# A change to a kernel

A Trainium2 kernel in Tile for eight cores. Each change is traced through the code before it is run; then its result is given, and at the end why.

## The inputs

From the reference program:

~~~python
kernel_name = 'mk_macaron_d1_jaxref_r8_f149ac'
_drawn_inputs = setup_float32
def setup_float32(seed: int=0):
    np.random.seed(seed)
    _w = jnp.asarray
    def _L0_attn_setup():
        import jax, jax.numpy as jnp
        import numpy as np
        H = 512
        D = H // 4
        key = jax.random.key(0)
        k1, k2, k3, k4, k5 = jax.random.split(key, 5)
        x = jax.random.normal(k1, (4, 512, H), dtype=jnp.float32)
        s_in = 1.0 / np.sqrt(H)
        Wqkv = jax.random.normal(k2, (H, 3 * D), dtype=jnp.float32) * s_in
        bqkv = jax.random.normal(k3, (3 * D,), dtype=jnp.float32) * 0.01
        Wo = jax.random.normal(k4, (D, H), dtype=jnp.float32) * (1.0 / np.sqrt(D))
        bo = jax.random.normal(k5, (H,), dtype=jnp.float32) * 0.01
        return {'x': x, 'Wqkv': Wqkv, 'bqkv': bqkv, 'Wo': Wo, 'bo': bo}
    _L0_attn_in = _L0_attn_setup()
    def _L0_ffn_setup():
        import jax, jax.numpy as jnp
        import numpy as np
        TOP_K = 2
        key = jax.random.key(0)
        k0, k1, k2 = jax.random.split(key, 3)
        B, S, D, H, E = (4, 256, 512, 512, 8)
        sc = 1.0 / np.sqrt(D).astype(np.float32)
        x = jax.random.normal(k0, (B, S, D), dtype=jnp.float32)
        W_gate = jax.random.normal(k1, (D, E), dtype=jnp.float32) * sc
        b_gate = jnp.zeros((E,), dtype=jnp.float32)
        W_e = jax.random.normal(k2, (E, D, H), dtype=jnp.float32) * sc
        b_e = jnp.zeros((E, H), dtype=jnp.float32)
        return {'x': x, 'W_gate': W_gate, 'b_gate': b_gate, 'W_e': W_e, 'b_e': b_e}
    _L0_ffn_in = _L0_ffn_setup()
    _d = {'L0_attn_x': _L0_attn_in['x'], 'L0_attn_Wqkv': _L0_attn_in['Wqkv'], 'L0_attn_bqkv': _L0_attn_in['bqkv'], 'L0_attn_Wo': _L0_attn_in['Wo'], 'L0_attn_bo': _L0_attn_in['bo'], 'L0_ffn_W_gate': _L0_ffn_in['W_gate'], 'L0_ffn_b_gate': _L0_ffn_in['b_gate'], 'L0_ffn_W_e': _L0_ffn_in['W_e'], 'L0_ffn_b_e': _L0_ffn_in['b_e']}
    _x0 = _d['L0_attn_x']
    _d['L0_attn_x'] = jax.random.normal(jax.random.fold_in(jax.random.key(0), 1), (4, 256, 512), dtype=_x0.dtype)
    del _x0
    return _d
def setup_float32(seed=0):
    import zlib
    import numpy as np
    out = dict(_drawn_inputs(seed))
    spreads = {'L0_ffn_b_gate': (0.0, 0.1), 'L0_ffn_b_e': (0.0, 0.1)}
    factors = {'L0_attn_bqkv': 2.964, 'L0_attn_bo': 4.171}
    for name, (base, spread) in spreads.items():
        noise = np.random.default_rng([zlib.crc32(name.encode()), seed]).standard_normal(out[name].shape)
        drawn = base * np.exp(spread * noise) if base else spread * noise
        out[name] = jnp.asarray(drawn.astype(out[name].dtype))
    for name, factor in factors.items():
        out[name] = (out[name] * factor).astype(out[name].dtype)
    return out
def setup_inputs():
    return {k: jnp.asarray(v).astype(jnp.bfloat16) for k, v in setup_float32(0).items()}
~~~

## The kernel

This version passes the check below.

~~~python
import concourse.tile as tile
import concourse.bass as bass
from concourse import mybir
from concourse.masks import make_identity
from concourse.libnrt import PhysicalAddress, get_dma_mask_from_physical, logical_to_physical_core_id
BF = mybir.dt.bfloat16
F32 = mybir.dt.float32
AF = mybir.ActivationFunctionType
OP = mybir.AluOpType
AX = mybir.AxisListType
ENG = mybir.EngineType
EPS = 1e-5
PIECES = ((0, 256), (256, 512))
H = 512
QSCALE = 1.0 / (128.0 ** 0.5)
def input_shard_spec():
    return {"L0_attn_x": (("core_a", "core_b"), None, None)}
def phys_of(arm, r):
    lg = arm.logical - arm.logical % 8 + r
    return logical_to_physical_core_id(lg % 128, arm.node_id_4)
def kernel(tc, ins, outs):
    nc = tc.nc
    x = ins["L0_attn_x"]
    we = ins["L0_ffn_W_e"]
    be = ins["L0_ffn_b_e"]
    wg = ins["L0_ffn_W_gate"]
    bg = ins["L0_ffn_b_gate"]
    wqkv = ins["L0_attn_Wqkv"]
    bqkv = ins["L0_attn_bqkv"]
    wo = ins["L0_attn_Wo"]
    bo = ins["L0_attn_bo"]
    out = outs[0].rearrange("b (h p) f -> p (b h) f", p=128)
    def after(dma, inst):
        tc.add_manual_dep(dma.ins, inst.ins.name,
                          mybir.DependencyInfo(mybir.DependencyClass.Sync, mybir.DependencyReason.DATA),
                          reason="keep the DMA engines free for the exchange")
    with tc.sbuf_pool(name="sb", bufs=1) as sb, \
         tc.sbuf_pool(name="rb", bufs=6) as rb, \
         tc.psum_pool(name="pf", bufs=5) as pf, \
         tc.psum_pool(name="pt", bufs=2) as pt, \
         tc.psum_pool(name="pd", bufs=1) as pd, \
         tc.manual_schedule(engines={ENG.PE, ENG.DVE, ENG.Activation, ENG.SP, ENG.Pool}):
        xall = sb.tile([128, 2, 512], BF, name="xall")
        nc.sync.dma_start(out=xall[:, 0], in_=x[0, 0:128])
        nc.sync.dma_start(out=xall[:, 1], in_=x[0, 128:256])
        ones = sb.tile([128, 512], BF, name="ones")
        nc.vector.memset(ones[:], 1.0)
        par_ac = nc.scalar.snap(nc.scalar.partition_id() % 2)
        par_dv = nc.vector.snap(nc.vector.partition_id() % 2)
        W = [sb.tile([128, 4, 512], BF, name=f"W{e}") for e in range(8)]
        def wsrc(par, j):
            src = par * 4 + j if j < 4 else (j - 4) + 4 - par * 4
            return we[bass.ds(src, 1)].rearrange("o (k p) h -> p (o k) h", p=128)
        wgs = sb.tile([128, 4, 8], BF, name="wgs")
        nc.sync.dma_start(out=wgs[:], in_=wg.rearrange("(k p) e -> p k e", p=128), allow_slow_non_contiguous=True)
        bgb = sb.tile([128, 8], BF, name="bgb")
        nc.sync.dma_start(out=bgb[:], in_=bg.rearrange("(o e) -> o e", o=1).to_broadcast([128, 8]))
        w0 = wsrc(par_ac, 0)
        nc.scalar.dma_start(out=W[0][:, 0:2], in_=w0[:, 0:2])
        nc.scalar.dma_start(out=W[0][:, 2:4], in_=w0[:, 2:4])
        tbl = sb.tile([128, 1], F32, name="tbl")
        nc.scalar.activation(tbl[:], ones[:, 0:1], AF.Exp)
        par_sp = nc.sync.snap(nc.sync.partition_id() % 2)
        nc.sync.dma_start(out=W[1][:], in_=wsrc(par_sp, 1))
        br1 = sb.tile([128, 2, 512], BF, name="br1")
        br2 = sb.tile([128, 2, 512], BF, name="br2")
        nc.sync.dma_start(out=br1[32:128:32, 0, :], in_=be[bass.ds(par_sp * 4, 3)])
        nc.sync.dma_start(out=br1[0:1, :, :], in_=be[bass.ds(par_sp * 4, 4)][0:4:3].rearrange("(o g) f -> o g f", o=1))
        nc.sync.dma_start(out=W[2][:], in_=wsrc(par_sp, 2))
        nc.sync.dma_start(out=br1[32:128:32, 1, :], in_=be[bass.ds(par_sp * 4 + 1, 3)])
        wos = sb.tile([128, 512], BF, name="wos")
        nc.sync.dma_start(out=wos[:], in_=wo[:, :])
        w3 = wsrc(par_sp, 3)
        nc.sync.dma_start(out=W[3][:, 0:2], in_=w3[:, 0:2])
        nc.sync.dma_start(out=W[3][:, 2:4], in_=w3[:, 2:4])
        bor = sb.tile([1, 512], BF, name="bor")
        nc.sync.dma_start(out=bor[:], in_=bo.rearrange("(o f) -> o f", o=1))
        bq = sb.tile([128, 3], BF, name="bq")
        nc.sync.dma_start(out=bq[:], in_=bqkv.rearrange("(j p) -> p j", p=128), allow_slow_non_contiguous=True)
        wq = sb.tile([128, 4, 384], BF, name="wq")
        nc.sync.dma_start(out=wq[:], in_=wqkv.rearrange("(k p) f -> p k f", p=128))
        for g in range(2):
            nc.sync.dma_start(out=br2[0:128:32, g, :], in_=be[bass.ds(par_sp * 4 if g == 0 else 4 - par_sp * 4, 4)])
        nc.sync.dma_start(out=W[4][:], in_=wsrc(par_sp, 4))
        ident = sb.tile([128, 128], BF, name="ident")
        make_identity(nc, ident[:])
        cst = sb.tile([128, 2], F32, name="cst")
        nc.gpsimd.memset(cst[:, 0:1], -0.5)
        nc.gpsimd.memset(cst[:, 1:2], 0.5)
        bg4 = sb.tile([128, 8], BF, name="bg4")
        nc.gpsimd.tensor_scalar(bg4[:], bgb[:], 0.25, None, OP.mult)
        recv = sb.tile([128, 512], BF, name="recv")
        kv = sb.tile([128, 2, 128], BF, name="kv")
        kvr = sb.tile([128, 2, 128], BF, name="kvr")
        gat = [sb.tile([128, 8, b - a], BF, name=f"gat{a}") for a, b in PIECES]
        y_part = sb.tile([128, 512], BF, name="y_part")
        dmy = pd.tile([128, 512], F32, name="dmy", tag="dmy")
        def warm(n, N=512):
            for i in range(n):
                nc.tensor.matmul(dmy[:, 0:N], lhsT=ones[:, 0:128], rhs=ones[:, 0:N], start=True, stop=True)
        def stats(src, tag):
            st = sb.tile([128, 6], F32, name=f"st{tag}")
            mv = sb.tile([128, 2], F32, name=f"mv{tag}")
            nc.vector.bn_stats(st[:], src)
            nc.vector.bn_aggr(mv[:], st[:])
            return mv
        def center(src, mv, tag):
            xc = sb.tile([128, 512], BF, name=f"xc{tag}")
            for h in range(2):
                nc.vector.tensor_scalar(xc[:, 256 * h:256 * h + 256], src[:, 256 * h:256 * h + 256], mv[:, 0:1], None, OP.subtract)
            return xc
        def powers(ss, eps, n, tag):
            v0 = sb.tile([128, 1], F32, name=f"v0{tag}")
            v1 = sb.tile([128, 1], F32, name=f"v1{tag}")
            rs = sb.tile([128, n], F32, name=f"rs{tag}")
            nc.gpsimd.tensor_scalar(v0[:], ss[:, 0:1], round(eps / EPS) / H, eps, OP.mult, OP.add)
            nc.gpsimd.tensor_scalar(v1[:], ss[:, 1:2], round(eps / EPS) / H, v0[:], OP.mult, OP.add)
            nc.gpsimd.tensor_tensor(rs[:], v1[:].to_broadcast([128, n]), cst[:, 0:n], OP.pow)
            return rs
        def transpose_pe(xc):
            tps = []
            for h in range(2):
                tp = pt.tile([128, 2, 128], BF, name="tp")
                for k in range(2):
                    c = 128 * (2 * h + k)
                    nc.tensor.transpose(tp[:, k], xc[:, c:c + 128], ident[:])
                tps.append(tp)
            return tps
        def evac_T(tps, tag, engines):
            t = [sb.tile([128, 2, 128], BF, name=f"xT{tag}_{h}") for h in range(2)]
            for h in range(2):
                if engines[h] == "v":
                    nc.vector.tensor_copy(t[h][:], tps[h][:])
                else:
                    nc.scalar.copy(t[h][:], tps[h][:])
            return t
        def diag(col, f, tag):
            dg = sb.tile([128, 128], BF, name=f"dg{tag}")
            nc.vector.tensor_scalar(dg[:], ident[:], col, f, OP.mult, OP.mult)
            return dg
        def spread_pe(dg):
            bp = pt.tile([128, 128], F32, name="bp", tag="tp")
            nc.tensor.matmul(bp[:], lhsT=ones[:, 0:128], rhs=dg[:], start=True, stop=True)
            return bp
        def gate_pe(xT):
            lp = pt.tile([128, 8], F32, name="lp", tag="tp")
            for k in range(4):
                nc.tensor.matmul(lp[:], lhsT=xT[k // 2][:, k % 2], rhs=wgs[:, k], start=(k == 0), stop=(k == 3))
            return lp
        def gate_mask(lp, rs, tag):
            lg = sb.tile([128, 8], F32, name=f"lg{tag}")
            nc.vector.scalar_tensor_tensor(lg[:], bg4[:], rs[:, 1:2], lp[:], OP.mult, OP.add)
            m8 = sb.tile([128, 8], F32, name=f"m8{tag}")
            nc.vector.max(m8[:], lg[:])
            nc.vector.memset(m8[:, 2:8], 3.0e38)
            mr = sb.tile([128, 8], F32, name=f"mr{tag}")
            nc.vector.match_replace(mr[:], m8[:], lg[:], -3.0e38)
            mk = sb.tile([128, 8], F32, name=f"mk{tag}")
            for g in range(2):
                if g == 1 and tag != "c":
                    continue
                off = par_dv * 4 if g == 0 else 4 - par_dv * 4
                nc.vector.tensor_scalar(mk[:, 4 * g:4 * g + 4], mr[:, bass.ds(off, 4)], -1.0e38, rs[:, 0:1], OP.is_le, OP.mult)
            return mk
        xsrc = {s: xall[:, bass.ds(par_dv if s == 0 else 1 - par_dv, 1), :].rearrange("p o f -> p (o f)") for s in (0, 1)}
        mv, xc, rs, xT, mk, sT = {}, {}, {}, {}, {}, {}
        def pre(s):
            mv[s] = stats(xsrc[s], s)
            ve = sb.tile([128, 1], F32, name=f"ve{s}")
            rs[s] = sb.tile([128, 2], F32, name=f"rs{s}")
            nc.gpsimd.tensor_scalar(ve[:], mv[s][:, 1:2], 16.0, 16.0 * EPS, OP.mult, OP.add)
            nc.gpsimd.tensor_tensor(rs[s][:], ve[:].to_broadcast([128, 2]), cst[:, 0:2], OP.pow)
            xc[s] = center(xsrc[s], mv[s], s)
        units = [(0, 1), (0, 0), (1, 1), (2, 1), (3, 1), (1, 0), (2, 0), (3, 0)]
        psu, done = {}, {}
        def bank(u):
            if u not in psu:
                psu[u] = pf.tile([128, 512], F32, name="ps")
            return psu[u]
        def main1(u, ks=range(4)):
            e, s = units[u]
            o = bank(u)
            for k in ks:
                done[u] = done.get(u, 0) + 1
                nc.tensor.matmul(o[:], lhsT=xT[s][k // 2][:, k % 2], rhs=W[e][:, k], start=(done[u] == 1), stop=(done[u] == 5))
        def bias1(us):
            for u in us:
                e, s = units[u]
                i = u % 4
                o = bank(u)
                done[u] = done.get(u, 0) + 1
                nc.tensor.matmul(o[:], lhsT=sT[s][32 * i:32 * i + 1, :], rhs=br1[32 * i:32 * i + 1, u // 4, :], start=(done[u] == 1), stop=(done[u] == 5))
        xr = sb.tile([128, 512], F32, name="xr")
        yacc = sb.tile([128, 512], F32, name="yacc")
        sx = sb.tile([128, 1], F32, name="sx")
        sr = sb.tile([128, 1], F32, name="sr")
        r7 = sb.tile([128, 512], BF, name="r7")
        def evac1(u):
            e, s = units[u]
            if u == 0:
                nc.scalar.activation(yacc[:], psu[u][:], AF.Relu, scale=mk[s][:, e:e + 1])
                return
            if u == 7:
                nc.scalar.activation(r7[:], psu[u][:], AF.Relu, scale=mk[s][:, e:e + 1], accum_out=sr[:])
                return
            r = rb.tile([128, 512], BF, name="r")
            nc.scalar.activation(r[:], psu[u][:], AF.Relu, scale=mk[s][:, e:e + 1])
            if s == 1:
                nc.vector.tensor_tensor(y_part[:] if u == 4 else yacc[:], yacc[:], r[:], OP.add)
            else:
                nc.vector.tensor_tensor(xr[:], xsrc[0] if u == 1 else xr[:], r[:], OP.add)
        def sT_make(dg, tag):
            bp = spread_pe(dg)
            t = sb.tile([128, 128], BF, name=f"sT{tag}")
            nc.scalar.copy(t[:], bp[:])
            return t
        warm(8)
        pre(1)
        tps1 = transpose_pe(xc[1])
        pre(0)
        xT[1] = evac_T(tps1, 1, "aa")
        dg1 = diag(rs[1][:, 1:2], 0.25, 1)
        main1(0)
        tps0 = transpose_pe(xc[0])
        xT[0] = evac_T(tps0, 0, "va")
        main1(2)
        sT[1] = sT_make(dg1, 1)
        lp1 = gate_pe(xT[1])
        dg0 = diag(rs[0][:, 1:2], 0.25, 0)
        mk[1] = gate_mask(lp1, rs[1], 1)
        main1(1)
        sT[0] = sT_make(dg0, 0)
        lp0 = gate_pe(xT[0])
        mk[0] = gate_mask(lp0, rs[0], 0)
        main1(3, (0, 1))
        bias1([0, 1, 2, 3])
        main1(3, (2, 3))
        swo = sb.tile([128, 1], F32, name="swo")
        wosc = sb.tile([128, 512], BF, name="wosc")
        nc.scalar.activation(wosc[:], wos[:], AF.Copy, accum_out=swo[:])
        wom = sb.tile([128, 1], F32, name="wom")
        nc.gpsimd.tensor_scalar(wom[:], swo[:], 1.0 / H, None, OP.mult)
        womb = sb.tile([128, 1], BF, name="womb")
        nc.gpsimd.tensor_copy(womb[:], wom[:])
        nc.gpsimd.tensor_scalar(wosc[:], wos[:], wom[:], None, OP.subtract)
        for u in (0, 2, 3, 1):
            evac1(u)
        main1(4)
        main1(5, (0, 1))
        bias1([4, 5, 6, 7])
        main1(5, (2, 3))
        evac1(4)
        evac1(5)
        main1(6)
        main1(7)
        rcs = sb.tile([128, 512], F32, name="rcs")
        src_ = sb.tile([128, 1], F32, name="srcs")
        with tc.collective(replica_groups=[list(range(8))], shared_outs=[recv[:], kvr[:]] + [g[:] for g in gat], sems=3 + len(PIECES)) as cc:
            def pair_send(dst, src, sem):
                for arm in tc.SwitchCoreId([ENG.Pool], n=128):
                    pdst = phys_of(arm, (arm.logical % 8) ^ 1)
                    pa = PhysicalAddress.from_phys(pdst)
                    mask = get_dma_mask_from_physical(arm.pa.phys, pdst)
                    cc.remote_dma(dst, src, remote_sem=cc.sems[sem], pid=pa.pnc, routing_id=pa.rid, dma_engine_mask=mask)
                    cc.wait_inc(cc.sems[sem], bin(mask).count("1"), acquire=[dst])
            pair_send(recv[:], y_part[:], 0)
            bqf = sb.tile([128, 3], F32, name="bqf")
            nc.gpsimd.tensor_copy(bqf[:], bq[:])
            bvb = sb.tile([128, 128], BF, name="bvb")
            nc.gpsimd.tensor_scalar(bvb[:], ones[:, 0:128], bqf[:, 2:3], None, OP.mult)
            bqb = sb.tile([128, 128], BF, name="bqb")
            nc.gpsimd.tensor_scalar(bqb[:], ones[:, 0:128], bqf[:, 0:1], QSCALE, OP.mult, OP.mult)
            rc = pf.tile([128, 512], F32, name="rc", tag="ps")
            nc.tensor.matmul(rc[:], lhsT=bvb[:], rhs=wos[:], start=True, stop=False)
            nc.tensor.matmul(rc[:], lhsT=ones[0:1, 0:128], rhs=bor[:], start=False, stop=True)
            evac1(6)
            x1add = nc.vector.scalar_tensor_tensor(xr[:], xr[:], 1.0, recv[:], OP.mult, OP.add, accum_out=sx[:])
            after(nc.sync.dma_start(out=W[5][:], in_=wsrc(par_sp, 5)), x1add)
            evac1(7)
            nc.scalar.activation(rcs[:], rc[:], AF.Copy, accum_out=src_[:])
            warm(5)
            m1 = sb.tile([128, 1], F32, name="m1")
            nc.vector.tensor_scalar(m1[:], sr[:], sx[:], 1.0 / H, OP.add, OP.mult)
            xcb = sb.tile([128, 512], BF, name="xcb")
            junk = sb.tile([128, 512], BF, name="junk")
            ss1 = sb.tile([128, 2], F32, name="ss1")
            for h in range(2):
                cs = slice(256 * h, 256 * h + 256)
                nc.vector.scalar_tensor_tensor(xcb[:, cs], xr[:, cs], m1[:], r7[:, cs], OP.subtract, OP.add)
                nc.scalar.activation(junk[:, cs], xcb[:, cs], AF.Square, accum_out=ss1[:, h:h + 1])
            rsb = powers(ss1, EPS, 1, "b")
            tps = transpose_pe(xcb)
            x2T = evac_T(tps, "b", "vv")
            kvp = pf.tile([128, 2, 128], F32, name="kvp", tag="ps")
            qp = pf.tile([128, 128], F32, name="qp", tag="ps")
            kvw = sb.tile([128, 2, 128], F32, name="kvw")
            qw = sb.tile([128, 128], F32, name="qw")
            for o, c in ((kvp[:, 0], 128), (kvp[:, 1], 256), (qp[:], 0)):
                for k in range(4):
                    nc.tensor.matmul(o, lhsT=wq[:, k, c:c + 128], rhs=x2T[k // 2][:, k % 2], start=(k == 0), stop=(k == 3))
            nc.scalar.copy(kvw[:], kvp[:])
            nc.scalar.activation(qw[:], qp[:], AF.Copy, scale=QSCALE)
            m1r = sb.tile([128, 1], F32, name="m1r")
            nc.vector.tensor_scalar(m1r[:], src_[:], 1.0 / H, m1[:], OP.mult, OP.add)
            xrr = sb.tile([128, 512], F32, name="xrr")
            nc.vector.tensor_tensor(xrr[:], xr[:], rcs[:], OP.add)
            dgb = diag(rsb[:, 0:1], 1.0, "b")
            rbc = spread_pe(dgb)
            warm(3)
            nc.vector.tensor_tensor(kv[:], kvw[:], rbc[:].rearrange("p (o k) -> p o k", o=1).to_broadcast([128, 2, 128]), OP.mult)
            pair_send(kvr[:], kv[:], 1)
            qT = sb.tile([128, 128], BF, name="qT")
            nc.vector.tensor_tensor(qT[:], qw[:], rbc[:], OP.mult)
            x1c = sb.tile([128, 512], F32, name="x1c")
            nc.vector.scalar_tensor_tensor(x1c[:], xrr[:], m1r[:], r7[:], OP.subtract, OP.add)
            vw = [sb.tile([128, 512], BF, name=f"vw{t}") for t in range(2)]
            vm = sb.tile([128, 2], BF, name="vm")
            vwp = pf.tile([128, 512], F32, name="vwp", tag="ps")
            nc.tensor.matmul(vwp[:], lhsT=kv[:, 1], rhs=wosc[:], start=True, stop=True)
            vmp = pf.tile([128, 2], F32, name="vmp", tag="ps")
            nc.tensor.matmul(vmp[:, 0:1], lhsT=kv[:, 1], rhs=womb[:], start=True, stop=True)
            nc.scalar.copy(vw[0][:], vwp[:])
            sp = pf.tile([128, 256], F32, name="sp", tag="ps")
            for t, src in ((0, kv), (1, kvr)):
                nc.tensor.matmul(sp[:, 128 * t:128 * t + 128], lhsT=qT[:], rhs=src[:, 0], start=True, stop=False)
                nc.tensor.matmul(sp[:, 128 * t:128 * t + 128], lhsT=bqb[:], rhs=src[:, 0], start=False, stop=True)
            nm = sb.tile([128, 1], F32, name="nm")
            smax = nc.vector.tensor_reduce(nm[:], sp[:], AX.X, OP.max, negate=True)
            for j in (6, 7):
                after(nc.sync.dma_start(out=W[j][:], in_=wsrc(par_sp, j)), smax)
            P = sb.tile([128, 256], BF, name="P")
            ssum = sb.tile([128, 1], F32, name="ssum")
            nc.scalar.activation(P[:], sp[:], AF.Exp, bias=nm[:], scale=1.0, accum_out=ssum[:])
            vwp2 = pf.tile([128, 512], F32, name="vwp2", tag="ps")
            nc.tensor.matmul(vwp2[:], lhsT=kvr[:, 1], rhs=wosc[:], start=True, stop=True)
            nc.tensor.matmul(vmp[:, 1:2], lhsT=kvr[:, 1], rhs=womb[:], start=True, stop=True)
            nc.vector.tensor_copy(vw[1][:], vwp2[:])
            warm(2)
            PT = []
            for t in range(2):
                tp = pt.tile([128, 128], BF, name="tpP", tag="tp")
                nc.tensor.transpose(tp[:], P[:, 128 * t:128 * t + 128], ident[:])
                PT.append(sb.tile([128, 128], BF, name=f"PT{t}"))
                (nc.scalar.copy if t else nc.vector.tensor_copy)(PT[t][:], tp[:])
            warm(1)
            rinv = sb.tile([128, 1], F32, name="rinv")
            nc.vector.reciprocal(rinv[:], ssum[:])
            nc.scalar.copy(vm[:], vmp[:])
            oph = []
            for h in range(2):
                o = pf.tile([128, 256], F32, name=f"op{h}", tag="ps")
                for t in range(2):
                    nc.tensor.matmul(o[:], lhsT=PT[t][:], rhs=vw[t][:, 256 * h:256 * h + 256], start=(t == 0), stop=(t == 1))
                oph.append(o)
            mup = pf.tile([128, 1], F32, name="mup", tag="ps")
            for t in range(2):
                nc.tensor.matmul(mup[:], lhsT=PT[t][:], rhs=vm[:, t:t + 1], start=(t == 0), stop=(t == 1))
            xcc = sb.tile([128, 512], BF, name="xcc")
            ss2 = sb.tile([128, 2], F32, name="ss2")
            for h in range(2):
                cs = slice(256 * h, 256 * h + 256)
                nc.vector.scalar_tensor_tensor(xcc[:, cs], oph[h][:], rinv[:], x1c[:, cs], OP.mult, OP.add)
                nc.scalar.activation(junk[:, cs], xcc[:, cs], AF.Square, accum_out=ss2[:, h:h + 1])
            rsc = powers(ss2, 16.0 * EPS, 2, "c")
            tps = transpose_pe(xcc)
            x3T = evac_T(tps, "c", "vv")
            x2 = sb.tile([128, 512], F32, name="x2")
            for h in range(2):
                cs = slice(256 * h, 256 * h + 256)
                nc.vector.scalar_tensor_tensor(x2[:, cs], oph[h][:], rinv[:], x1c[:, cs], OP.mult, OP.add)
            m2 = sb.tile([128, 1], F32, name="m2")
            nc.vector.scalar_tensor_tensor(m2[:], mup[:], rinv[:], m1r[:], OP.mult, OP.add)
            dgc = diag(rsc[:, 1:2], 0.25, "c")
            ps2 = {}
            accs = [[sb.tile([128, b - a], F32, name=f"acc{a}_{t}") for t in range(2)] for a, b in PIECES]
            def bank2(e):
                if e not in ps2:
                    pool, tag = (pf, "ps") if e < 5 else (pt, "tp") if e < 7 else (pd, "dmy")
                    ps2[e] = pool.tile([128, 512], F32, name="ps2", tag=tag)
                return ps2[e]
            opened2 = set()
            def main2(u):
                p, e = divmod(u, 8)
                a, b = PIECES[p]
                o = bank2(e)
                second = u in opened2
                opened2.add(u)
                for k in range(4):
                    nc.tensor.matmul(o[:, a:b], lhsT=x3T[k // 2][:, k % 2], rhs=W[e][:, k, a:b], start=(k == 0 and not second), stop=(k == 3 and second))
            def bias2(es, a, b):
                for e in es:
                    i = e % 4
                    o = bank2(e)
                    us = [8 * p + e for p, (c, d) in enumerate(PIECES) if a <= c and d <= b]
                    second = us[0] in opened2
                    opened2.update(us)
                    nc.tensor.matmul(o[:, a:b], lhsT=sTc[32 * i:32 * i + 1, :], rhs=br2[32 * i:32 * i + 1, e // 4, a:b], start=not second, stop=second)
            held = {}
            def evac2(u):
                p, e = divmod(u, 8)
                a, b = PIECES[p]
                r = rb.tile([128, b - a], BF, name="r2")
                nc.scalar.activation(r[:], ps2[e][:, a:b], AF.Relu, scale=mkc[:, e:e + 1])
                even, odd = accs[p]
                if p + 1 == len(PIECES):
                    n = (b - a) // 2
                    for h in range(2):
                        cs = slice(n * h, n * h + n)
                        if e == 0:
                            nc.vector.scalar_tensor_tensor(even[:, cs], x2[:, a + n * h:a + n * h + n], m2[:], r[:, cs], OP.add, OP.add)
                        else:
                            nc.vector.tensor_tensor(gat[p][:, 0, cs] if e == 7 else even[:, cs], even[:, cs], r[:, cs], OP.add)
                elif e == 0:
                    nc.vector.scalar_tensor_tensor(even[:], x2[:, a:b], m2[:], r[:], OP.add, OP.add)
                elif e == 1:
                    held[p] = r
                elif e == 2:
                    nc.vector.tensor_tensor(odd[:], held[p][:], r[:], OP.add)
                elif e == 7:
                    nc.vector.tensor_tensor(gat[p][:, 0], even[:], r[:], OP.add)
                elif e == 4:
                    nc.vector.tensor_tensor(odd[:], odd[:], r[:], OP.add)
                else:
                    nc.vector.tensor_tensor(even[:], even[:], r[:], OP.add)
                if e == 5 and p + 1 < len(PIECES):
                    nc.vector.tensor_tensor(even[:], even[:], odd[:], OP.add)
            def collect(p):
                a, b = PIECES[p]
                groups = [(range(0, 8), 2 + p)] if p + 1 < len(PIECES) else [(range(0, 4), 2 + p), (range(4, 8), 3 + p)]
                for arm in tc.SwitchCoreId([ENG.Pool, ENG.SP], n=128):
                    r_ = arm.logical % 8
                    p0 = phys_of(arm, 0)
                    for ranks, sem in groups:
                        lo, hi = ranks[0], ranks[-1] + 1
                        if r_ != 0:
                            if r_ in ranks:
                                pa = PhysicalAddress.from_phys(p0)
                                mask = get_dma_mask_from_physical(arm.pa.phys, p0)
                                cc.remote_dma(gat[p][:, r_], gat[p][:, 0], remote_sem=cc.sems[sem], pid=pa.pnc, routing_id=pa.rid, dma_engine_mask=mask)
                        else:
                            tot = sum(bin(get_dma_mask_from_physical(phys_of(arm, q), p0)).count("1") for q in ranks if q)
                            cc.wait_inc(cc.sems[sem], tot, acquire=[gat[p][:, lo:hi]])
                            nc.sync.dma_start(out=out[:, lo:hi, a:b], in_=gat[p][:, lo:hi])
            p0 = PIECES[0][1]
            main2(0)
            lpc = gate_pe(x3T)
            main2(1)
            main2(2)
            sTc = sT_make(dgc, "c")
            mkc = gate_mask(lpc, rsc, "c")
            main2(3)
            bias2([0, 1, 2, 3], 0, p0)
            for u in range(4):
                evac2(u)
            for p in range(len(PIECES)):
                if p:
                    bias2([0, 1, 2, 3], *PIECES[p])
                    for u in range(8 * p, 8 * p + 4):
                        main2(u)
                        evac2(u)
                bias2([4, 5, 6, 7], *PIECES[p])
                for u in range(8 * p + 4, 8 * p + 8):
                    main2(u)
                    evac2(u)
                collect(p)
~~~

## The check

Each version is built for the chip and then run in the instruction-level simulator with its race detector on. The run must end, and the outputs must be finite and agree with the reference within bounds. A version can fail by a data race, a semaphore race, a deadlock, NaN or inf, wrong values, a read of memory that it has not written, or a refusal by the build. The simulator fills memory that was never written with NaN and refuses most reads of bytes that still belong to an earlier tile. Tile gives a tile its slot at its first write; tiles of one tag take their slots in the order in which the code first writes them, while other ready work may be reordered; a deadlock over slots is found when the kernel is built.

## Change 1, to the kernel above

~~~diff
--- before.py
+++ after.py
@@ -109,13 +109,12 @@
             for h in range(2):
                 nc.vector.tensor_scalar(xc[:, 256 * h:256 * h + 256], src[:, 256 * h:256 * h + 256], mv[:, 0:1], None, OP.subtract)
             return xc
-        def powers(ss, eps, n, tag):
+        def powers(ss, c, n, tag):
             v0 = sb.tile([128, 1], F32, name=f"v0{tag}")
-            v1 = sb.tile([128, 1], F32, name=f"v1{tag}")
             rs = sb.tile([128, n], F32, name=f"rs{tag}")
-            nc.gpsimd.tensor_scalar(v0[:], ss[:, 0:1], round(eps / EPS) / H, eps, OP.mult, OP.add)
-            nc.gpsimd.tensor_scalar(v1[:], ss[:, 1:2], round(eps / EPS) / H, v0[:], OP.mult, OP.add)
-            nc.gpsimd.tensor_tensor(rs[:], v1[:].to_broadcast([128, n]), cst[:, 0:n], OP.pow)
+            nc.gpsimd.tensor_scalar(v0[:], ss[:, 0:1], c * EPS, None, OP.add)
+            for i in range(n):
+                nc.gpsimd.tensor_scalar(rs[:, i:i + 1], ss[:, 1:2], v0[:], (0.5 if i else -0.5), OP.add, OP.pow)
             return rs
         def transpose_pe(xc):
             tps = []
@@ -287,8 +286,8 @@
             for h in range(2):
                 cs = slice(256 * h, 256 * h + 256)
                 nc.vector.scalar_tensor_tensor(xcb[:, cs], xr[:, cs], m1[:], r7[:, cs], OP.subtract, OP.add)
-                nc.scalar.activation(junk[:, cs], xcb[:, cs], AF.Square, accum_out=ss1[:, h:h + 1])
-            rsb = powers(ss1, EPS, 1, "b")
+                nc.scalar.activation(junk[:, cs], xcb[:, cs], AF.Square, scale=(1.0 / H) ** 0.5, accum_out=ss1[:, h:h + 1])
+            rsb = powers(ss1, 1.0, 1, "b")
             tps = transpose_pe(xcb)
             x2T = evac_T(tps, "b", "vv")
             kvp = pf.tile([128, 2, 128], F32, name="kvp", tag="ps")
@@ -360,8 +359,8 @@
             for h in range(2):
                 cs = slice(256 * h, 256 * h + 256)
                 nc.vector.scalar_tensor_tensor(xcc[:, cs], oph[h][:], rinv[:], x1c[:, cs], OP.mult, OP.add)
-                nc.scalar.activation(junk[:, cs], xcc[:, cs], AF.Square, accum_out=ss2[:, h:h + 1])
-            rsc = powers(ss2, 16.0 * EPS, 2, "c")
+                nc.scalar.activation(junk[:, cs], xcc[:, cs], AF.Square, scale=(16.0 / H) ** 0.5, accum_out=ss2[:, h:h + 1])
+            rsc = powers(ss2, 16.0, 2, "c")
             tps = transpose_pe(xcc)
             x3T = evac_T(tps, "c", "vv")
             x2 = sb.tile([128, 512], F32, name="x2")
@@ -426,7 +425,7 @@
                     nc.vector.tensor_tensor(even[:], even[:], odd[:], OP.add)
             def collect(p):
                 a, b = PIECES[p]
-                groups = [(range(0, 8), 2 + p)] if p + 1 < len(PIECES) else [(range(0, 4), 2 + p), (range(4, 8), 3 + p)]
+                groups = [(range(0, 8), 2 + p)] if p + 1 < len(PIECES) else [(range(0, 1), None), (range(1, 4), 2 + p), (range(4, 8), 3 + p)]
                 for arm in tc.SwitchCoreId([ENG.Pool, ENG.SP], n=128):
                     r_ = arm.logical % 8
                     p0 = phys_of(arm, 0)
@@ -438,8 +437,9 @@
                                 mask = get_dma_mask_from_physical(arm.pa.phys, p0)
                                 cc.remote_dma(gat[p][:, r_], gat[p][:, 0], remote_sem=cc.sems[sem], pid=pa.pnc, routing_id=pa.rid, dma_engine_mask=mask)
                         else:
-                            tot = sum(bin(get_dma_mask_from_physical(phys_of(arm, q), p0)).count("1") for q in ranks if q)
-                            cc.wait_inc(cc.sems[sem], tot, acquire=[gat[p][:, lo:hi]])
+                            tot = sem and sum(bin(get_dma_mask_from_physical(phys_of(arm, q), p0)).count("1") for q in ranks if q)
+                            if sem:
+                                cc.wait_inc(cc.sems[sem], tot, acquire=[gat[p][:, lo:hi]])
                             nc.sync.dma_start(out=out[:, lo:hi, a:b], in_=gat[p][:, lo:hi])
             p0 = PIECES[0][1]
             main2(0)
~~~

### Trace

1. The diff, hunk by hunk.
 - `powers`: the signature becomes `(ss, c, n, tag)`. Tile `v1` disappears, `v0` becomes `ss[:,0:1] + c*EPS`, and `rs` is written column by column by `nc.gpsimd.tensor_scalar(... OP.add, OP.pow)`.
 - First norm: the Square into `junk`/`ss1` gains `scale=(1.0/H)**0.5`, and the call becomes `powers(ss1, 1.0, 1, "b")`.
 - Second norm: the Square into `ss2` gains `scale=(16.0/H)**0.5`, and the call becomes `powers(ss2, 16.0, 2, "c")`.
 - `collect`, groups: the last piece has three groups, `(0..0, None)`, `(1..3, 2+p)`, `(4..7, 3+p)`.
 - `collect`, rank 0: `tot` and `wait_inc` are guarded by `sem`. The store to `out` stays for every group. Touched: `gat[1]`, `cc.sems[3]`, `cc.sems[4]`, the SP queue.

2. Arithmetic of the first norm. Before: `v0 = ss0/512 + 1e-5`, because `round(EPS/EPS)/H` = 1/512; `v1 = ss1/512 + v0`; `rs = v1^-0.5`. After: the Trainium skill's ScalarE page gives `func(scale * in + bias)`, so the scale is applied before the square. Each summand is (x·sqrt(1/512))² = x²/512, and `accum_out` sums 256 of them per half. Then `v0 = ss0' + 1.0*1e-5`, and `rs[:,0] = (ss1' + v0)^-0.5`. The value is the same apart from fp32 rounding.

3. Arithmetic of the second norm. Before: factor round(16)/512 = 16/512 and constant 16·1e-5. After: scale² = 16/512, and `c * EPS` = 16·1e-5. For i=0 the exponent is -0.5, for i=1 it is 0.5. The removed form used `cst[:, 0:n]`, whose columns are memset to -0.5 and 0.5. `gate_mask` reads `rs[:,1:2]` against the bias and `rs[:,0:1]` as multiplier, and `diag(rsc[:, 1:2], 0.25, "c")` reads column 1. Column 1 is still std·4, and 0.25 restores it. No factor is applied twice: `xcc` itself is not scaled.

4. Does any other reader depend on the unscaled sums or on `junk`? `ss1` and `ss2` are read only by `powers`. `junk` is only ever written, by ScalarE in both places, so its smaller bf16 contents reach nothing. `EPS` is still a module name, and `cst` is still read in `pre`. No reader of `v1` remains. That closes on the names in the printed code.

5. Legality of the new GpSimd operands. `nc.gpsimd.tensor_scalar(rs[:, i:i + 1], ss[:, 1:2], v0[:], ±0.5, OP.add, OP.pow)` has input [128,1] F32 in SBUF, output [128,1] F32 in SBUF, a per-partition scalar `v0` of [128,1] F32, and an immediate. No PSUM is named, so the ban on GpSimd there is not touched. The mix of a pointer scalar first and an immediate second already occurs in `bqb`: `bqf[:, 0:1], QSCALE, OP.mult, OP.mult`. `OP.pow` on this engine occurs in `pre` as a tensor_tensor. The Trainium skill does not say whether pow is accepted as the second op of a tensor_scalar on GpSimd. The ALU op is of one enum and the same engine evaluates it, but this combination has no printed precedent, so a small refusal risk is kept.

6. Domain of pow: the base is a sum of squares plus at least 1e-5, so it is positive; no NaN or inf arises. The two-op order is (in op0 s0) op1 s1, as `tensor_scalar(v0, ss, a, eps, mult, add)` in the removed lines also relied on. So the add comes first and the power second, as wanted.

7. Ordering among the three or two GpSimd instructions. `v0` is written from `ss[:,0:1]`, then read as a scalar by the next instruction. `ss[:,1:2]` is written by ScalarE's second Square. All are tile accesses, so the dependency tracker places the waits. Each Q7 core reads only its own 16 partitions here, so the hazard between different cores does not occur even aside from those waits. For n=2 the second instruction writes `rs[:,1:2]`, disjoint from column 0. `diag` for "b" reads `rsb[:,0:1]`, written at i=0 with n=1. Both columns for "c" are written before `dgc`. No unwritten byte is read.

8. `collect(0)`: `p + 1 < len(PIECES)` is 1 < 2, so groups = [(0..7, 2)]. `sem` = 2 is truthy, so `tot` is the sum of popcounts for q = 1..7, as before, followed by the same wait and store of `gat[0][:, 0:8]`.

9. `collect(1)`, non-zero arms. Rank 1: in group `range(0,1)` the test `r_ in ranks` is false, so `cc.sems[None]` is never indexed. In `range(1,4)` it is true and it sends to `gat[1][:,1]` with sem 3; in `range(4,8)` it is false. Rank 3 sends on sem 3. Rank 4 sends once on sem 4, and so does rank 7. Each rank sends exactly once.

10. `collect(1)`, rank 0. Group 0: ranks[0]=0, ranks[-1]+1=1, so lo,hi = 0,1. `tot = None and ...` short-circuits to None, and no wait is made. The store is `out[:, 0:1, 256:512]` from `gat[1][:, 0:1]`, both [128,1,256]. Group 1: lo,hi = 1,4, sem 3, q = 1,2,3. The old group `range(0,4)` skipped q=0 and gave the same total. Group 2: lo,hi = 4,8, sem 4, q = 4..7, unchanged. `sems=3+2` gives indices 0..4, so 4 is in range. Increments equal waits, and each semaphore has one group of senders.

11. Is the unwaited store ordered with its data? `gat[1][:,0]` is written by VectorE in `evac2(15)`, e=7, in two halves `cs` = 0:128 and 128:256, before `collect(1)` in program order. Both halves are covered by the SP read, so the tracker gives it a wait on VectorE. No core sends into column 0: senders use `gat[p][:, r_]` with `r_` from 1 to 7. The missing acquire therefore guards no remote write. In the other arms `remote_dma` already reads `gat[p][:, 0]` with no acquire, resting on that same local dependency.

12. Coverage and overlap of `out`. The columns 256:512 are stored for slots 0, 1..3 and 4..7, disjoint and complete. The arriving remote writes go to slots 1..7, while the new store reads slot 0, so no bytes meet.

13. Could the additional SP DMA block something? In rank 0's arm, SP's first store needs VectorE's result only. VectorE waits on nothing from `collect(1)`, so no cycle forms. The later stores wait on acquires met by other cores, and those cores need nothing from rank 0's stores. Other arms still have empty SP work, as before.

14. Pools: `v1b` and `v1c` are removed, nothing grows, and the PSUM tags `ps`, `tp`, `dmy` are untouched.

15. Weighing. No arithmetic difference beyond rounding was found, semaphore totals balance, and indices stay in range. The riskiest new access is rank 0's read of `gat[1][:, 0:1]` without a wait. It is closed by `nc.vector.tensor_tensor(gat[p][:, 0, cs] if e == 7 ...)` as a tracked local write and by the sends that target only `r_` ≥ 1. The remaining doubt is acceptance of `OP.pow` in a GpSimd tensor_scalar. The forecast is that the version passes.

Verdict before the run: it passes the check (chance of passing: 85 in 100).

### Result

The version was refused by the build.

~~~text
AssertionError: tensor_scalar on nc.gpsimd: op0=add and op1=pow must each be one of bypass, add, subtract, mult, max, min, is_equal, is_gt, is_ge, is_le, is_lt, the Pool engine's TENSOR_SCALAR op set (neuron-cc: NCC_IXCG966 "Instruction engine check failed (Pool)"; a bit-vector op pair is a Vector-engine-only form there, NCC_IBIR766). not_equal and the bit-vector ops run on nc.vector.tensor_scalar; divide, pow, mod and abs_max on neither engine's tensor_scalar
~~~

## Trying a fix

The message refuses a `tensor_scalar` on `nc.gpsimd` with op0=add and op1=pow: pow is outside the Pool engine's op set, and neither engine's `tensor_scalar` takes it. The only such line is the change's loop in `powers`, `(0.5 if i else -0.5), OP.add, OP.pow`, run once for "b" and twice for "c". Step 5 suspected this combination but let it stand. The old code used pow only in a `tensor_tensor`, as `pre` still does. A repair must keep the add in a `tensor_scalar` and take both powers through `tensor_tensor`, with -0.5 and 0.5 from `cst`. Moving the line to VectorE would be refused too. The scales folded into the Squares and the bare `c * EPS` stay. No other printed `tensor_scalar` uses pow.

~~~diff
--- before.py
+++ after.py
@@ -114,6 +114,7 @@
             rs = sb.tile([128, n], F32, name=f"rs{tag}")
             nc.gpsimd.tensor_scalar(v0[:], ss[:, 0:1], c * EPS, None, OP.add)
-            for i in range(n):
-                nc.gpsimd.tensor_scalar(rs[:, i:i + 1], ss[:, 1:2], v0[:], (0.5 if i else -0.5), OP.add, OP.pow)
+            v1 = sb.tile([128, 1], F32, name=f"v1{tag}")
+            nc.gpsimd.tensor_scalar(v1[:], ss[:, 1:2], v0[:], None, OP.add)
+            nc.gpsimd.tensor_tensor(rs[:], v1[:].to_broadcast([128, n]), cst[:, 0:n], OP.pow)
             return rs
         def transpose_pe(xc):
~~~

Pow now appears only in the `tensor_tensor` form that the passing version built, and the new add has the pointer scalar and `None` of the `wosc` subtraction. The base is ss0 + ss1 + c * EPS, already scaled by the Squares. `v1` returns at its old size, so space is no worse. The refusal came before any run, so a fault in `collect` could still be hidden; its counts of slots 1 to 3 and 4 to 7 balance, and slot 0 is local. Chance of passing: 90 in 100.

The patched version passed the check.

The run confirms that `OP.pow` was the fault and that `tensor_tensor` takes it; the patched version was not run on a chip. The patch cures the fault for the check. It gives up the change's fusion of add and pow and its removal of `v1`, and keeps the Square scales. The plan above said that a repair must keep the add in a `tensor_scalar`; that is too strict, because the message refuses only the pow, and Pool can also add in a `tensor_tensor`. The Square scales and the split in `collect` passed together with it, so none is proven alone.

## Why change 1 failed

The deciding rule comes from the message: a Pool `tensor_scalar` has its own op set, and pow is not in it. The build applies it to the first traced call, `powers(ss1, 1.0, 1, "b")`. Before the change the exponents were data in `cst`, and the Pool `tensor_scalar` calls used mult, add and subtract alone.

On a chip. The build refuses this version, so no program exists and nothing reaches a chip.

The trace in hindsight. Step 5 went wrong. It quoted the fatal instruction, argued that "the ALU op is of one enum and the same engine evaluates it", and then admitted that the combination "has no printed precedent". That membership in the enum means legality for every instruction form was assumed. The printed code gave a warning: in the passing kernel pow appears in two lines, both `tensor_tensor`, and `powers` read its exponents from a two-column constant tile. That pattern suggests the limit but does not state it; the op set itself is known only from the message. Step 6 built on the same assumption by working out the domain and operand order of an instruction that the build refuses. Step 15 named the true spot as the remaining doubt but ranked rank 0's read of `gat[1][:, 0:1]` above it. The patched version keeps that unwaited store and passed, so steps 10 and 11 hold in the simulator. The scale arithmetic of steps 2 and 3 also stands.

To carry over. When a change puts an ALU op into either op position of a `tensor_scalar`, check it against the op set of that instruction on that engine. By the message, divide, pow, mod and abs_max are outside the set on Pool and on VectorE alike, although `tensor_tensor` on Pool accepts pow.
